# A change to a kernel

A Trainium2 kernel in raw Bass. Each change is traced through the code before it is run; then its result is given, and at the end why.

## The inputs

The reference program's inputs, by name, type and shape:

~~~text
L0_attn_x: float32 [2, 1024, 128]
L0_attn_ln_scale: float32 [128]
L0_attn_ln_bias: float32 [128]
L0_attn_wq: float32 [128, 128]
L0_attn_wk: float32 [128, 128]
L0_attn_wv: float32 [128, 128]
L0_ffn_gate_W: float32 [128, 8]
L0_ffn_W1: float32 [8, 128, 64]
L0_ffn_b1: float32 [8, 64]
L0_ffn_W2: float32 [8, 64, 128]
L0_ffn_b2: float32 [8, 128]
L0_ffn_Ws1: float32 [128, 64]
L0_ffn_bs1: float32 [64]
L0_ffn_Ws2: float32 [64, 128]
L0_ffn_bs2: float32 [128]
L0_ffn_route_scale: float32 []
L1_attn_Wq: float32 [128, 1024]
L1_attn_Wk: float32 [128, 512]
L1_attn_Wv: float32 [128, 512]
L1_attn_Wo: float32 [1024, 128]
L1_ffn_scale: float32 [128]
L1_ffn_gate_w: float32 [16, 128]
L1_ffn_gate_b: float32 [16]
L1_ffn_mlp1_w: float32 [16, 256, 128]
L1_ffn_mlp1_b: float32 [16, 256]
L1_ffn_mlp2_w: float32 [16, 128, 128]
L1_ffn_mlp2_b: float32 [16, 128]
~~~

## The kernel

This version passes the check below. Parts that the changes do not touch are left out, as marked.

~~~python
# ... lines 1 to 3 stand in the diff
F32 = mybir.dt.float32
BF16 = mybir.dt.bfloat16
F32R = mybir.dt.float32r
ALU = mybir.AluOpType
ACT = mybir.ActivationFunctionType
AX_X = mybir.AxisListType.X
P = 128
B, S, D = 2, 1024, 128
T = B * S
NT = T // P
TB = S // P
CH = 512
NCH = T // CH
H0, HD0 = 16, 8
NPAIR = B * H0 // 2
NST = 6 * HD0
SHIFTS = 2 * NST
# ... lines 21 to 24 left out
E1, K1, F1 = 16, 4, 128
ALPHA, LIMIT = 1.702, 7.0
LOW, HIGH = -3.0e38, 3.0e38
SCALE0 = 1.0 / 128.0 ** 0.5
def wait_from(engine, sem, count):
    if not isinstance(count, int) or count > 0:
        engine.wait_ge(sem, count)
class Tensors:
    pass
class Chain:
    def __init__(self, engine, sem):
        self.engine, self.sem, self.n = engine, sem, 0
    def after(self, instruction):
        self.n += 1
        instruction.then_inc(self.sem, 1)
        self.engine.wait_ge(self.sem, self.n)
class Moments:
    def __init__(self, sb, name):
        self.raw = sb(f"{name}_raw", [P, NT, 6])
        self.both = sb(f"{name}_both", [P, NT, 2])
        self.of_root = sb(f"{name}_of_root", [P, NT])
        self.root = sb(f"{name}_root", [P, NT])
        self.inverse = sb(f"{name}_inverse", [P, NT])
        self.mean, self.variance = self.both[:, :, 0], self.both[:, :, 1]
def find_moments(dve, chain, src, moments):
    for tile in range(NT):
        last = dve.bn_stats(moments.raw[:, tile, :], src[:, tile, :])
    chain.after(last)
    for tile in range(NT):
        last = dve.bn_aggr(moments.both[:, tile, :], moments.raw[:, tile, :])
    chain.after(last)
def normalise(dve, chain, dst, src, moments, eps, root_asked, root_given, turn, ready=None):
    find_moments(dve, chain, src, moments)
    dve.tensor_scalar(moments.of_root[:, :], moments.variance, eps, None, ALU.add).then_inc(root_asked, 1)
    dve.wait_ge(root_given, turn + 1)
    chain.after(dve.reciprocal(moments.inverse[:, :], moments.root[:, :]))
    for tile in range(NT):
        last = dve.tensor_scalar(dst[:, tile, :], src[:, tile, :], moments.both[:, tile, 0:1], moments.inverse[:, tile:tile + 1],
                                 ALU.subtract, ALU.mult)
        if ready is not None and tile % 4 == 3:
            last.then_inc(ready, 1)
    if ready is None:
        chain.after(last)
def take_root(act, moments, root_asked, root_given, turn):
    act.wait_ge(root_asked, turn + 1)
    act.activation(moments.root[:, :], moments.of_root[:, :], ACT.Sqrt).then_inc(root_given, 1)
def transpose_tiles(pe, dst_bank, src, identity, chunk):
    for c in range(CH // P):
        last = pe.transpose(dst_bank[:, c * P:(c + 1) * P], src[:, chunk * (CH // P) + c, :], identity)
    return last
STACKS = 4
def load_pair(sp, t, pair, stack, loaded):
    q_dram, k_dram = t.parts_dram
    for x in range(2):
        head = bass.ds(pair * (2 * HD0) + x * HD0, HD0)
        first = x * NST
        for part in range(3):
            rows = slice(first, first + (3 - part) * HD0)
# ... lines 83 to 85 left out
def layer0_project(nc, t, d):
    ctx = ExitStack()
    with ctx:
        def sb(name, shape, dt=F32):
            return ctx.enter_context(nc.sbuf_tensor(name, shape, dt))
        def sem(name):
            return ctx.enter_context(nc.semaphore(name))
        normedT = sb("l0_normedT", [P, T])
        moments = Moments(sb, "l0_token")
        first_inverse = sb("l0_first_inverse", [P, NT])
# ... lines 96 to 101 left out
        x_in, w_in = sem("x_in"), sem("w_in")
        dve_step, root_asked, root_given = sem("dve_step"), sem("root_asked"), sem("root_given")
        normed_ready, tr_ready, tr_out = sem("normed_ready"), sem("tr_ready"), sem("tr_out")
# ... lines 105 to 109 left out
        NW = 8
        with nc.Block() as block:
# ... lines 112 to 136 left out
            def _(pool):
# ... lines 138 to 142 left out
                for u in range(2 * NCH):
                    which, c, cols = unit(u)
# ... lines 145 to 149 left out
            def _(dve):
# ... lines 151 to 168 left out
                for u in range(2 * NCH):
                    which, c, cols = unit(u)
# ... lines 171 to 175 left out
                for c in range(NCH):
                    b, first = c // (NCH // B), c % (NCH // B) * 4
# ... lines 178 to 220 left out
MAX_LEAD = 22
PROB_STEPS = 4
def layer0_attention(nc, t):
    assert 20 <= MAX_LEAD <= 26 and MAX_LEAD % 2 == 0
    TILES = 2 * TB
    TURN_AT = (2 * TILES - MAX_LEAD) // 2 + 1
    ctx = ExitStack()
    with ctx:
        def sb(name, shape, dt=F32):
            return ctx.enter_context(nc.sbuf_tensor(name, shape, dt))
        def ps(name, shape):
            return ctx.enter_context(nc.psum_tensor(name, shape, F32))
        def sem(name):
            return ctx.enter_context(nc.semaphore(name))
# ... lines 235 to 238 left out
        inverse = sb("inverse", [P, 2, P // 8])
# ... lines 240 to 243 left out
        summed = ps("summed", [P, CH])
# ... lines 245 to 254 left out
        def each_pair(engine, body):
            body(0, 0)
            with engine.Fori(0, NPAIR // 4 - 1) as g:
                for s in range(1, 5):
                    body(g, s)
            for s in range(1, 4):
                body(NPAIR // 4 - 1, s)
# ... lines 262 to 278 left out
                def body(g, s):
                    if ahead(g, s, 1):
                        sp.wait_ge(shift_ready, g * 4 + (s + 2))
                        subtract((s + 1) % STACKS)
                    if ahead(g, s, 3):
                        if not first(g, s):
                            sp.wait_ge(score_ready, g * (4 * 32) + s * 32)
                        load_pair(sp, t, g * 4 + (s + 3), (s + 3) % STACKS, loaded[(s + 3) % STACKS])
# ... lines 287 to 362 left out
                def body(g, s):
                    for k in range(TB):
                        for j in range(4):
                            act.wait_ge(score_ready, g * (4 * 32) + (s * 32 + 4 * k + j + 1))
                            if j == 0 and (k >= PROB_STEPS or not first(g, s)):
                                act.wait_ge(used, g * (4 * TB) + (s * TB + k - PROB_STEPS + 1))
                            act.activation(probs[:, k % PROB_STEPS, j, :], score_bank[j % 2][:, :], ACT.Exp, scale=SCALE0).then_inc(prob_ready, 1)
                            if k == 0 and j == 1 and not first(g, s):
                                take(g, s - 1)
# ... lines 372 to 453 left out
        last = dve.max(out=top[:, tile, :], in_=padded[:, tile, 0:experts])
# ... lines 455 to 457 left out
        last = dve.match_replace(out=marked[:, tile, :], in_to_replace=wanted[:, tile, :],
                                 in_values=padded[:, tile, :], imm_value=HIGH)
# ... lines 460 to 466 left out
def layer0_mixture(nc, t, d):
    NP0 = E0 * F0 // P
    NU = NP0 + 1
# ... lines 470 to 472 left out
        def sb(name, shape, dt=F32):
            return ctx.enter_context(nc.sbuf_tensor(name, shape, dt))
        def ps(name, shape, dt=F32):
            return ctx.enter_context(nc.psum_tensor(name, shape, dt))
        def sem(name):
            return ctx.enter_context(nc.semaphore(name))
        normed = sb("m0_normed", [P, NT, D])
        inT = sb("m0_inT", [P, T])
        moments = Moments(sb, "m0_token")
        gate_w = sb("m0_gate_w", [P, E0])
        route = sb("m0_route", [P, 1])
        w1 = sb("m0_w1", [P, NP0, 2, F0])
        ws1 = sb("m0_ws1", [P, P])
        w2 = sb("m0_w2", [P, NP0, D])
        ws2 = sb("m0_ws2", [P, D])
        b1 = sb("m0_b1", [P, NU])
# ... lines 489 to 492 left out
        padded = sb("m0_padded", [P, NT, pad])
        marked = sb("m0_marked", [P, NT, pad])
        top, wanted = sb("m0_top", [P, NT, 8]), sb("m0_wanted", [P, NT, 8])
        weight = sb("m0_weight", [P, NT, E0])
        rest = sb("m0_rest", [P, NT, E0])
        total = sb("m0_total", [P, 2, NT])
        parts = sb("m0_parts", [P, NT, 3, E0], BF16)
        weightT = sb("m0_weightT", [3 * E0, T], BF16)
# ... lines 501 to 505 left out
        hid_bank = [ps(f"m0_hid{i}", [P, CH]) for i in range(2)]
        wgt_bank = [ps(f"m0_wgt{i}", [P, CH]) for i in range(2)]
        sum_bank, turn_bank = ps("m0_sum", [P, CH]), ps("m0_turn", [P, NT // 4, D])
        gate_bank = ps("m0_gate", [P, NT, E0])
        part_bank = ps("m0_part", [3 * E0, CH], BF16)
        w_in, dve_step, root_asked, root_given = sem("w_in"), sem("dve_step"), sem("root_asked"), sem("root_given")
        low_set, normed_ready, tr_ready, tr_out = sem("low_set"), sem("normed_ready"), sem("tr_ready"), sem("tr_out")
        gate_ready, prob_ready, cast_ready = sem("gate_ready"), sem("prob_ready"), sem("cast_ready")
        parts_ready, partT_ready, partT_out = sem("parts_ready"), sem("partT_ready"), sem("partT_out")
        hid_ready, act_ready, wgt_ready, weighed_ready = sem("hid_ready"), sem("act_ready"), sem("wgt_ready"), sem("weighed_ready")
        shared_used = sem("shared_used")
        sum_ready, out_ready, turn_ready, added = sem("sum_ready"), sem("out_ready"), sem("turn_ready"), sem("added")
        NW = 14
# ... lines 519 to 524 left out
        def is_first(c):
            return isinstance(c, int) and c == 0
        def is_last(c):
            return isinstance(c, int) and c == NCH - 1
# ... lines 529 to 623 left out
                def body(c):
                    if not is_first(c):
                        leave(c - 1)
                    if not is_last(c):
                        for j in range(NU):
                            activate(c + 1, j)
# ... lines 630 to 642 left out
                def up(c, j):
                    m = ORDER[j]
                    wait_from(pe, act_ready, c * NU + (j - 1 if j else 0))
                    w = w1[:, m, :, :].rearrange("p e f -> p (e f)") if m < NP0 else ws1[:, :]
                    pe.matmul(hid_bank[j % 2][:, :], w, inT[:, bass.ds(c * CH, CH)], start=True, stop=True).then_inc(hid_ready, 1)
# ... lines 648 to 694 left out
QB = 4
# ... lines 696 to 706 left out
    yield "use", tile
# ... lines 708 to 747 left out
def layer1_attention(nc, t, d):
    SLOTS = 4
    ctx = ExitStack()
    with ctx:
        def sb(name, shape, dt=F32):
            return ctx.enter_context(nc.sbuf_tensor(name, shape, dt))
        def ps(name, shape):
            return ctx.enter_context(nc.psum_tensor(name, shape, F32))
        def sem(name):
            return ctx.enter_context(nc.semaphore(name))
        normed = sb("a1_normed", [P, NT, D])
        moments = Moments(sb, "a1_token")
        inT = [sb(f"a1_inT{i}", [P, T], F32R) for i in range(2)]
# ... lines 761 to 773 left out
        weight = sb("a1_weight", [P, 4, QB])
        inverse = sb("a1_inverse", [P, 4, QB])
# ... lines 776 to 778 left out
        turn_bank = [ps(f"a1_turn{i}", [P, CH]) for i in range(2)]
# ... lines 780 to 782 left out
        dve_step, root_asked, root_given = sem("dve_step"), sem("root_asked"), sem("root_given")
        normed_ready, tr_ready, tr_out = sem("normed_ready"), sem("tr_ready"), sem("tr_out")
        tr_low, w_high, w_split = sem("tr_low"), sem("w_high"), sem("w_split")
        summed_ready, high_ready = sem("rotation_summed"), sem("rotation_high")
        w_in, wo_in, cast_ready = sem("w_in"), sem("wo_in"), sem("cast_ready")
# ... lines 788 to 793 left out
        heads_ready, out_ready, out_taken, added = sem("heads_ready"), sem("out_ready"), sem("out_taken"), sem("added")
# ... lines 795 to 863 left out
        def exponentiate(act, n):
            k, c = divmod(n, QB)
            act.activation(probs[:, k % 2, c, 0:row_width(n)], scores[n % 2][:, 0:row_width(n)], ACT.Exp,
                           bias=lowest[:, n % 8:n % 8 + 1], accum_out=weight[:, k % 4, c:c + 1]).then_inc(prob_ready, 1)
# ... lines 868 to 875 left out
        with nc.Block() as block:
# ... lines 877 to 893 left out
            def _(pool):
# ... lines 895 to 926 left out
                def body(g, last):
                    for what, n in attention_order(last):
# ... lines 929 to 932 left out
                        if what == "close":
                            b, _, half = BLOCKS[n]
                            xs = t.x[:, b * TB + half * QB:b * TB + half * QB + QB, :]
# ... lines 936 to 940 left out
            def _(dve):
# ... lines 942 to 945 left out
                for c in range(NCH):
                    cols = slice(c * CH, (c + 1) * CH)
# ... lines 948 to 979 left out
            def _(act):
# ... lines 981 to 994 left out
                def body(g, last):
                    for what, n in attention_order(last):
# ... lines 997 to 1003 left out
                        if what == "place" and n[1] >= NROT:
                            act.wait_ge(v_ready, from_one(copies(g, *n)))
                            act.activation(place_of(*n), proj_bank[:, :], ACT.Copy).then_inc(v_taken, 1)
# ... lines 1007 to 1011 left out
                        if what == "take":
                            act.wait_ge(used, from_one(g * NTURN + TURNED_BY[n]))
                            act.wait_ge(out_ready, from_one(g * NB + max(n - 1, 0)))
                            act.activation(headsT[:, n % 2, :], sum_bank[:, :], ACT.Copy).then_inc(heads_ready, 1)
                each_head(act, body)
            @block.tensor
            def _(pe):
                for s in (rot_ready, v_ready, score_ready, turn_ready, used, out_ready):
                    pe.sem_inc(s, 1)
                for c in range(NCH):
                    pe.wait_ge(normed_ready, c + 1)
                    transpose_tiles(pe, scores[c // 2][:, c % 2 * CH:(c % 2 + 1) * CH], normed, t.identity[:, :], c).then_inc(tr_ready, 1)
                pe.wait_ge(w_split, 1)
                pe.wait_ge(cast_ready, 2)
                for u in range(NPROJ):
                    if u < 2:
                        pe.wait_ge(tr_low, u + 1)
# ... lines 1029 to 1032 left out
                pe.wait_ge(tr_low, NCH)
# ... lines 1034 to 1039 left out
                def body(g, last):
                    for what, n in attention_order(last):
# ... lines 1042 to 1049 left out
                        if what == "project":
                            if n == (0, 0):
                                pe.wait_ge(w_split, g + 2)
# ... lines 1053 to 1059 left out
                        if what == "turn":
# ... lines 1061 to 1065 left out
                            for c in range(skipped(k, j) // P, QB):
                                last_turn = pe.transpose(turn_bank[m % 2][:, c * P:(c + 1) * P], probs[:, k % 2, c, j * P:(j + 1) * P], t.identity[:, :])
# ... lines 1068 to 1076 left out
                                      start=(j == 0), stop=(TURNED_BY[k] == m + 1)).then_inc(used, 1)
                        if what == "output":
                            pe.wait_ge(heads_ready, from_one(g * NB + (n + 1)))
                            if n == 0:
                                pe.wait_ge(wo_in, (g + 1) * 32)
                            for c in range(QB):
                                last_out = pe.matmul(proj_bank[:, c * P:(c + 1) * P], headsT[:, n % 2, c * P:(c + 1) * P],
# ... lines 1084 to 1092 stand in the diff
            return ctx.enter_context(nc.sbuf_tensor(name, shape, dt))
        def ps(name, shape, dt=F32):
            return ctx.enter_context(nc.psum_tensor(name, shape, dt))
# ... lines 1096 to 1339 stand in the diff
    with ctx:
        def sb(name, shape, dt=F32):
            return ctx.enter_context(nc.sbuf_tensor(name, shape, dt))
        t.x = sb("x", [P, NT, D])
        t.identity = sb("identity", [P, P])
        t.mask32 = sb("mask32", [P, P])
# ... lines 1346 to 1349 left out
        with ExitStack() as early:
            def early_sb(name, shape, dt=F32):
                return early.enter_context(nc.sbuf_tensor(name, shape, dt))
            t.normed0 = early_sb("normed0", [P, NT, D])
            t.affine0 = early_sb("affine0", [P, 2, D])
# ... lines 1355 to 1361 left out
def shape_constants():
    import numpy as np
# ... lines 1364 to 1367 left out
    cos, sin = np.cos(angle).T, np.sin(angle).T
    cos, sin = np.concatenate([cos, cos]), np.concatenate([-sin, sin])
    scale = f32(1.0) / np.sqrt(f32(D1))
    rope = np.stack([cos * scale, sin * scale, cos, sin]).astype(f32)
    spread0 = np.zeros((3, E0, E0 * F0 // P, P), f32)
    for e in range(E0):
        m, side = divmod(e, 2)
        spread0[:, e, m, side * F0:(side + 1) * F0] = 1.0
    later = np.triu(np.ones((P, P), bool), 1)
    return {"identity": np.eye(P, dtype=f32), "mask": np.where(later, f32(LOW), f32(0.0)).astype(f32),
            "rope": rope, "spread0": spread0.reshape(3 * E0, -1, P)}
def kernel(**inputs):
    import numpy as np
# ... lines 1381 to 1403 left out
~~~

## The check

Each version is built for the chip and then run in the instruction-level simulator with its race detector on. The run must end, and the outputs must be finite and agree with the reference within bounds. A version can fail by a data race, a semaphore race, a deadlock, NaN or inf, wrong values, a read of memory that it has not written, or a refusal by the build. The simulator fills memory that was never written with NaN and refuses most reads of bytes that still belong to an earlier tile.

## Change 1, to the kernel above

~~~diff
--- before.py
+++ after.py
@@ -1,3 +1,4 @@
+import math
 from contextlib import ExitStack
 import concourse.bass as bass
 from concourse import mybir
@@ -1084,9 +1085,17 @@
                                                      w_o[:, BLOCKS[n][1], :], start=True, stop=True)
                             last_out.then_inc(out_ready, 1)
                 each_head(pe, body)
+GLU_TOP = LIMIT / (1.0 + math.exp(-ALPHA * LIMIT))
 def layer1_mixture(nc, t, d, out):
     pad = E1 + 8 - K1
     SIDE = LIMIT + 1.0
+    UNITS = E1 + 1
+    N = NCH * UNITS
+    LOADED = 4
+    GROUPS = E1 // LOADED
+    QT = CH // P
+    OWN = 3
+    HID, DOWN, GATED = 3, 3, 4
     ctx = ExitStack()
     with ctx:
         def sb(name, shape, dt=F32):
@@ -1096,244 +1105,349 @@
         def sem(name):
             return ctx.enter_context(nc.semaphore(name))
         normed = sb("m1_normed", [P, NT, D])
-        layer_in = sb("m1_layer_in", [P, NT, D])
-        inT = sb("m1_inT", [P, T])
+        in_part = [sb(f"m1_inT{i}", [P, T], F32R) for i in range(2)]
         moments = Moments(sb, "m1_token")
         first_inverse = sb("m1_first_inverse", [P, NT])
+        second_root = sb("m1_second_root", [P, NT])
         scaleT = sb("m1_scaleT", [P, 1])
         gate_w, gate_b = sb("m1_gate_w", [P, E1]), sb("m1_gate_b", [P, E1])
-        w1 = [sb(f"m1_w1_{i}", [P, F1]) for i in range(2)]
-        w2 = [sb(f"m1_w2_{i}", [P, D]) for i in range(2)]
+        gate_part = [sb(f"m1_gate_part{i}", [P, E1], F32R) for i in range(2)]
+        w1 = sb("m1_w1", [P, E1, F1])
+        w1_part = [sb(f"m1_w1_part{i}", [P, E1, F1], F32R) for i in range(2)]
+        w2 = sb("m1_w2", [P, E1, D])
         b1, b2 = sb("m1_b1", [P, E1]), sb("m1_b2", [E1, D])
         padded = sb("m1_padded", [P, NT, pad])
         marked = sb("m1_marked", [P, NT, pad])
         top, wanted = sb("m1_top", [P, NT, 8]), sb("m1_wanted", [P, NT, 8])
-        weight = sb("m1_weight", [P, NT, E1])
-        powers = sb("m1_powers", [P, NT, E1])
+        weight, powers = sb("m1_weight", [P, NT, E1]), sb("m1_powers", [P, NT, E1])
+        side = sb("m1_side", [P, NT, E1])
         total = sb("m1_total", [P, 2, NT])
         weightT = sb("m1_weightT", [E1, T])
-        column = [sb(f"m1_column{i}", [P, NT, 1]) for i in range(2)]
-        linear, sigm = sb("m1_linear", [P, 4, CH]), sb("m1_sigm", [P, 4, CH])
-        gated = sb("m1_gated", [P, 4, CH])
-        scaled = sb("m1_scaled", [P, 2, 4, D])
-        AHEAD, AHEAD_LOW = 3, 4
-        hid_bank = [ps(f"m1_hid{i}", [P, CH]) for i in range(4)]
-        down_bank = [ps(f"m1_down{i}", [P, 4, D]) for i in range(2)]
-        spare_bank = [ps(f"m1_spare{i}", [P, CH]) for i in range(2)]
-        gate_bank = down_bank[0][:, 0:NT * E1 // D, :].rearrange("p k d -> p (k d)").rearrange("p (t e) -> p t e", e=E1)
+        gated = sb("m1_gated", [P, GATED, CH])
+        scaled = sb("m1_scaled", [P, 2, D])
+        hid_bank = [ps(f"m1_hid{i}", [P, CH]) for i in range(HID)]
+        down_bank = [ps(f"m1_down{i}", [P, QT, D]) for i in range(DOWN)]
+        turn_bank = ps("m1_turn", [P, CH])
+        gate_bank = ps("m1_gate", [P, NT, E1])
         w_in, dve_step, root_asked, root_given = sem("w_in"), sem("dve_step"), sem("root_asked"), sem("root_given")
-        low_set, normed_ready, tr_ready, tr_out = sem("low_set"), sem("normed_ready"), sem("tr_ready"), sem("tr_out")
-        input_ready, residual_ready = sem("input_ready"), sem("residual_ready")
-        gate_taken = sem("gate_taken")
-        gate_ready, exp_asked, exp_given, weight_ready = sem("gate_ready"), sem("exp_asked"), sem("exp_given"), sem("weight_ready")
-        wT_ready, wT_out, bias_ready, bias_added = sem("wT_ready"), sem("wT_out"), sem("bias_ready"), sem("bias_added")
-        up_in = [sem(f"up_in{i}") for i in range(2)]
-        down_in = [sem(f"down_in{i}") for i in range(2)]
-        column_ready = sem("column_ready")
-        hid_ready, linear_ready, sigm_ready, gated_ready = sem("hid_ready"), sem("linear_ready"), sem("sigm_ready"), sem("gated_ready")
-        down_ready, scaled_ready, added, stored = sem("down_ready"), sem("scaled_ready"), sem("added"), sem("stored")
+        up_in = [sem(f"up_in{i}") for i in range(GROUPS)]
+        down_in = [sem(f"down_in{i}") for i in range(GROUPS)]
+        low_set, gate_split, w_split = sem("low_set"), sem("gate_split"), sem("w_split")
+        normed_ready, tr_ready, tr_high, tr_low = sem("normed_ready"), sem("tr_ready"), sem("tr_high"), sem("tr_low")
+        residual_ready, gate_ready = sem("residual_ready"), sem("gate_ready")
+        exp_asked, exp_given, weight_ready = sem("exp_asked"), sem("exp_given"), sem("weight_ready")
+        wT_ready, wT_out = sem("wT_ready"), sem("wT_out")
+        hid_ready, glu_ready, clamped = sem("hid_ready"), sem("glu_ready"), sem("clamped")
+        down_ready, summed, scaled_ready, added = sem("down_ready"), sem("summed"), sem("scaled_ready"), sem("added")
+        stored = sem("stored")
         NW = 5
-        N = 2 * NCH
-        PAIRS = E1 // 2
-        def each_pair(engine, body):
-            body(0)
-            with engine.Fori(1, PAIRS - 1) as i:
-                body(i)
-            body(PAIRS - 1)
-        def is_last(i):
-            return isinstance(i, int) and i == PAIRS - 1
-        def is_first(i):
-            return isinstance(i, int) and i == 0
+        ROUTED = [slice(0, QT), slice(QT, NT)]
+        NORMALISE_AT, TURN_AT, LOWER_AT = {1: 1, 2: 2, 3: 3}, {3: 1, 5: 2, 7: 3}, {4: 1, 6: 2, 8: 3}
+        GATE_AT, ORDER_AT, MARK_AT, ASK_AT, WEIGH_AT = 9, 10, 11, 12, 13
+        RESIDUAL_AT, TURN_WEIGHT_AT = {12: 1, 14: 2, 15: 3}, {14: 1, 15: 2, 16: 3}
+        SPLIT_AT = {1: 2, 4: 3}
+        def expert(n):
+            return n // UNITS * E1 + min(n % UNITS, E1)
+        def unit_of(u):
+            return u // E1 * UNITS + u % E1
         with nc.Block() as block:
             @block.sync
             def _(sp):
                 def load(dst, src):
                     sp.dma_start(dst, src).then_inc(w_in, 16)
-                def load_up(e, par):
-                    sp.dma_start(w1[par][:, :], d["L1_ffn_mlp1_w"][bass.ds(e * P, P), :]).then_inc(up_in[par], 16)
-                def load_down(e, par):
-                    sp.dma_start(w2[par][:, :], d["L1_ffn_mlp2_w"][bass.ds(e * P, P), :]).then_inc(down_in[par], 16)
+                def load_up(g):
+                    rows = slice(g * LOADED * P, (g + 1) * LOADED * P)
+                    sp.dma_start(w1[:, g * LOADED:(g + 1) * LOADED, :],
+                                 d["L1_ffn_mlp1_w"][rows, :].rearrange("(e p) f -> p e f", p=P)).then_inc(up_in[g], 16)
+                def load_down(g):
+                    rows = slice(g * LOADED * P, (g + 1) * LOADED * P)
+                    sp.dma_start(w2[:, g * LOADED:(g + 1) * LOADED, :],
+                                 d["L1_ffn_mlp2_w"][rows, :].rearrange("(e p) f -> p e f", p=P)).then_inc(down_in[g], 16)
                 load(scaleT[:, :], d["L1_ffn_scale"].rearrange("(p a) -> p a", a=1))
                 load(gate_w[:, :], d["L1_ffn_gate_w"])
+                load_up(0)
                 load(gate_b[:, :], d["L1_ffn_gate_b"].partition_broadcast(P))
                 load(b1[:, :], d["L1_ffn_mlp1_b"])
                 load(b2[:, :], d["L1_ffn_mlp2_b"])
-                for par in range(2):
-                    load_up(par, par)
-                    load_down(par, par)
-                with sp.Fori(0, PAIRS - 1) as i:
-                    for par in range(2):
-                        sp.wait_ge(hid_ready, i * N + (par + 1) * NCH)
-                        load_up(i * 2 + (par + 2), par)
-                        sp.wait_ge(down_ready, i * N + (par + 1) * NCH)
-                        load_down(i * 2 + (par + 2), par)
+                load_down(0)
+                for g in range(1, GROUPS):
+                    load_up(g)
+                    load_down(g)
                 for c in range(NCH):
-                    sp.wait_ge(added, (E1 - 1) * NCH + c + 1)
+                    sp.wait_ge(summed, (c + 1) * UNITS * OWN)
+                    sp.wait_ge(added, (c + 1) * UNITS)
                     b, first = c // (NCH // B), c % (NCH // B) * CH
-                    sp.dma_start(out[b, first:first + CH, :].rearrange("(t p) d -> p t d", p=P), t.x[:, 4 * c:4 * c + 4, :]).then_inc(stored, 16)
+                    sp.dma_start(out[b, first:first + CH, :].rearrange("(t p) d -> p t d", p=P),
+                                 t.x[:, QT * c:QT * (c + 1), :]).then_inc(stored, 16)
                 sp.wait_ge(stored, 16 * NCH)
             @block.gpsimd
             def _(pool):
                 pool.memset(padded[:, :, E1:pad], LOW).then_inc(low_set, 1)
                 pool.memset(wanted[:, :, K1:8], LOW).then_inc(low_set, 1)
-                pool.wait_ge(input_ready, NCH)
-                pool.tensor_tensor(t.x[:, :, :], t.x[:, :, :], layer_in[:, :, :], ALU.add).then_inc(residual_ready, 1)
-                def body(i):
-                    for n in range(N):
-                        pool.wait_ge(sigm_ready, i * N + (n + 1))
-                        wait_from(pool, down_ready, i * N + (n - 3))
-                        pool.tensor_tensor(gated[:, n % 4, :], linear[:, n % 4, :], sigm[:, n % 4, :], ALU.mult).then_inc(gated_ready, 1)
-                each_pair(pool, body)
+                pool.wait_ge(w_in, 16 * NW)
+                pool.tensor_copy(gate_part[0][:, :], gate_w[:, :]).then_inc(gate_split, 1)
+                pool.wait_ge(gate_split, 1)
+                pool.tensor_tensor(gate_part[1][:, :], gate_w[:, :], gate_part[0][:, :].bitcast(F32), ALU.subtract).then_inc(gate_split, 1)
+                def split_up(g):
+                    of = slice(g * LOADED, (g + 1) * LOADED)
+                    pool.wait_ge(up_in[g], 16)
+                    pool.tensor_copy(w1_part[0][:, of, :], w1[:, of, :]).then_inc(w_split, 1)
+                    pool.wait_ge(w_split, 2 * g + 1)
+                    pool.tensor_tensor(w1_part[1][:, of, :], w1[:, of, :], w1_part[0][:, of, :].bitcast(F32), ALU.subtract).then_inc(w_split, 1)
+                def clamp(u):
+                    pool.wait_ge(glu_ready, u + 1)
+                    pool.tensor_scalar(gated[:, u % GATED, :], gated[:, u % GATED, :], GLU_TOP, None, ALU.min).then_inc(clamped, 1)
+                split_up(0)
+                split_up(1)
+                clamp(0)
+                for n in range(N):
+                    c, e = divmod(n, UNITS)
+                    if c == 0 and e in SPLIT_AT:
+                        split_up(SPLIT_AT[e])
+                    if e < E1 and expert(n) + 1 < NCH * E1:
+                        clamp(expert(n) + 1)
+                    if e == 0:
+                        pool.wait_ge(residual_ready, c + 1)
+                    else:
+                        pool.wait_ge(added, n)
+                    pool.wait_ge(scaled_ready, n + 1)
+                    xs = t.x[:, QT * c + OWN, :]
+                    pool.tensor_tensor(xs, xs, scaled[:, n % 2, :], ALU.add).then_inc(added, 1)
             @block.vector
             def _(dve):
                 chain = Chain(dve, dve_step)
-                find_moments(dve, chain, t.x, moments)
-                dve.tensor_scalar(moments.of_root[:, :], moments.variance, 1e-5, None, ALU.add).then_inc(root_asked, 1)
-                dve.wait_ge(root_given, 1)
-                chain.after(dve.reciprocal(first_inverse[:, :], moments.root[:, :]))
-                chain.after(dve.tensor_tensor(moments.of_root[:, :], first_inverse[:, :], first_inverse[:, :], ALU.mult))
-                chain.after(dve.tensor_tensor(moments.of_root[:, :], moments.of_root[:, :], moments.variance, ALU.mult))
-                dve.tensor_scalar(moments.of_root[:, :], moments.of_root[:, :], 1e-5, None, ALU.add).then_inc(root_asked, 1)
-                dve.wait_ge(root_given, 2)
-                chain.after(dve.reciprocal(moments.inverse[:, :], moments.root[:, :]))
-                chain.after(dve.tensor_tensor(moments.inverse[:, :], moments.inverse[:, :], first_inverse[:, :], ALU.mult))
-                for dst, inverse, ready in ((normed, moments.inverse, normed_ready), (layer_in, first_inverse, input_ready)):
-                    for tile in range(NT):
-                        last = dve.tensor_scalar(dst[:, tile, :], t.x[:, tile, :], moments.both[:, tile, 0:1], inverse[:, tile:tile + 1],
-                                                 ALU.subtract, ALU.mult)
-                        if tile % 4 == 3:
-                            last.then_inc(ready, 1)
-                def lower(i, n):
-                    dve.wait_ge(hid_ready, i * N + (n + 1))
-                    wait_from(dve, gated_ready, i * N + (n - 3))
-                    dve.tensor_scalar(linear[:, n % 4, :], hid_bank[n % 4][:, :], b1[:, bass.ds(i * 2 + n // NCH, 1)], LIMIT,
-                                      ALU.add, ALU.min).then_inc(linear_ready, 1)
-                def fetch(i, par):
-                    dve.tensor_scalar(column[par][:, :, :], weight[:, :, bass.ds(i * 2 + par, 1)], SIDE, None, ALU.mult).then_inc(column_ready, 1)
+                def find(r):
+                    tiles = range(ROUTED[r].start, ROUTED[r].stop)
+                    of = ROUTED[r]
+                    for tile in tiles:
+                        last = dve.bn_stats(moments.raw[:, tile, :], t.x[:, tile, :])
+                    chain.after(last)
+                    for tile in tiles:
+                        last = dve.bn_aggr(moments.both[:, tile, :], moments.raw[:, tile, :])
+                    chain.after(last)
+                    dve.tensor_scalar(moments.of_root[:, of], moments.variance[:, of], 1e-5, None, ALU.add).then_inc(root_asked, 1)
+                    dve.wait_ge(root_given, 2 * r + 1)
+                    chain.after(dve.reciprocal(first_inverse[:, of], moments.root[:, of]))
+                    chain.after(dve.tensor_tensor(moments.of_root[:, of], first_inverse[:, of], first_inverse[:, of], ALU.mult))
+                    chain.after(dve.tensor_tensor(moments.of_root[:, of], moments.of_root[:, of], moments.variance[:, of], ALU.mult))
+                    dve.tensor_scalar(moments.of_root[:, of], moments.of_root[:, of], 1e-5, None, ALU.add).then_inc(root_asked, 1)
+                    dve.wait_ge(root_given, 2 * r + 2)
+                    chain.after(dve.reciprocal(moments.inverse[:, of], second_root[:, of]))
+                    chain.after(dve.tensor_tensor(moments.inverse[:, of], moments.inverse[:, of], first_inverse[:, of], ALU.mult))
+                def normalise_chunk(c):
+                    for tile in range(QT * c, QT * (c + 1)):
+                        last = dve.tensor_scalar(normed[:, tile, :], t.x[:, tile, :], moments.both[:, tile, 0:1],
+                                                 moments.inverse[:, tile:tile + 1], ALU.subtract, ALU.mult)
+                    last.then_inc(normed_ready, 1)
+                def lower(c):
+                    cols = slice(c * CH, (c + 1) * CH)
+                    dve.wait_ge(tr_high, c + 1)
+                    dve.scalar_tensor_tensor(out=in_part[1][:, cols], in0=turn_bank[:, :], scalar=scaleT[:, 0:1],
+                                             in1=in_part[0][:, cols].bitcast(F32), op0=ALU.mult, op1=ALU.subtract).then_inc(tr_low, 1)
+                def order_experts(r):
+                    of = ROUTED[r]
+                    count = of.stop - of.start
+                    dve.wait_ge(gate_ready, r + 1)
+                    chain.after(dve.tensor_tensor(padded[:, of, 0:E1], gate_bank[:, of, :],
+                                                  gate_b[:, :].unsqueeze(1).broadcast_to([P, count, E1]), ALU.add))
+                    for tile in range(of.start, of.stop):
+                        last = dve.max(out=top[:, tile, :], in_=padded[:, tile, 0:E1])
+                    chain.after(last)
+                    chain.after(dve.tensor_copy(wanted[:, of, 0:K1], top[:, of, 0:K1]))
+                def mark_experts(r):
+                    of = ROUTED[r]
+                    for tile in range(of.start, of.stop):
+                        last = dve.match_replace(out=marked[:, tile, :], in_to_replace=wanted[:, tile, :],
+                                                 in_values=padded[:, tile, :], imm_value=HIGH)
+                    chain.after(last)
+                def ask_powers(r):
+                    of = ROUTED[r]
+                    count = of.stop - of.start
+                    dve.tensor_tensor(weight[:, of, :], padded[:, of, 0:E1],
+                                      top[:, of, 0].unsqueeze(2).broadcast_to([P, count, E1]), ALU.subtract).then_inc(exp_asked, 1)
+                    chain.after(dve.tensor_scalar(marked[:, of, 0:E1], marked[:, of, 0:E1], HIGH, None, ALU.is_equal))
+                def weigh(r):
+                    of = ROUTED[r]
+                    count = of.stop - of.start
+                    dve.wait_ge(exp_given, r + 1)
+                    chain.after(dve.tensor_tensor(weight[:, of, :], powers[:, of, :], marked[:, of, 0:E1], ALU.mult))
+                    chain.after(dve.reduce_sum(total[:, 0, of], weight[:, of, :], AX_X))
+                    chain.after(dve.reciprocal(total[:, 1, of], total[:, 0, of]))
+                    chain.after(dve.tensor_tensor(weight[:, of, :], weight[:, of, :],
+                                                  total[:, 1, of].unsqueeze(2).broadcast_to([P, count, E1]), ALU.mult))
+                    last = dve.tensor_scalar(side[:, of, :], weight[:, of, :], SIDE, None, ALU.mult)
+                    last.then_inc(weight_ready, 1)
+                    dve.wait_ge(weight_ready, r + 1)
+                def add_input(c):
+                    for tile in range(QT * c, QT * (c + 1)):
+                        last = dve.scalar_tensor_tensor(out=t.x[:, tile, :], in0=normed[:, tile, :], scalar=second_root[:, tile:tile + 1],
+                                                        in1=t.x[:, tile, :], op0=ALU.mult, op1=ALU.add)
+                    last.then_inc(residual_ready, 1)
+                def sum_up(n):
+                    c, e = divmod(n, UNITS)
+                    dve.wait_ge(down_ready, n + 1)
+                    if e == 0:
+                        dve.wait_ge(residual_ready, c + 1)
+                    for k in range(OWN):
+                        tile = QT * c + k
+                        if e:
+                            dve.wait_ge(summed, OWN * (n - 1) + k + 1)
+                        scale = side[:, tile, e:e + 1] if e < E1 else 1.0
+                        dve.scalar_tensor_tensor(out=t.x[:, tile, :], in0=down_bank[n % DOWN][:, k, :], scalar=scale,
+                                                 in1=t.x[:, tile, :], op0=ALU.mult, op1=ALU.add).then_inc(summed, 1)
+                find(0)
+                normalise_chunk(0)
                 dve.wait_ge(w_in, 16 * NW)
-                for n in range(AHEAD_LOW):
-                    lower(0, n)
+                lower(0)
                 dve.wait_ge(low_set, 2)
-                dve.wait_ge(gate_ready, 1)
-                dve.tensor_tensor(padded[:, :, 0:E1], gate_bank, gate_b[:, :].unsqueeze(1).broadcast_to([P, NT, E1]),
-                                  ALU.add).then_inc(gate_taken, 1)
-                dve.wait_ge(gate_taken, 1)
-                choose(dve, chain, padded, E1, K1, top, wanted, marked)
-                dve.tensor_tensor(weight[:, :, :], padded[:, :, 0:E1], top[:, :, 0].unsqueeze(2).broadcast_to([P, NT, E1]),
-                                  ALU.subtract).then_inc(exp_asked, 1)
-                dve.wait_ge(exp_given, 1)
-                chain.after(dve.tensor_tensor(weight[:, :, :], powers[:, :, :], marked[:, :, 0:E1], ALU.mult))
-                chain.after(dve.reduce_sum(total[:, 0, :], weight[:, :, :], AX_X))
-                chain.after(dve.reciprocal(total[:, 1, :], total[:, 0, :]))
-                dve.tensor_tensor(weight[:, :, :], weight[:, :, :], total[:, 1, :].unsqueeze(2).broadcast_to([P, NT, E1]),
-                                  ALU.mult).then_inc(weight_ready, 1)
-                dve.wait_ge(weight_ready, 1)
-                for par in range(2):
-                    fetch(0, par)
-                dve.wait_ge(residual_ready, 1)
-                def body(i):
-                    for n in range(N):
-                        if n + AHEAD_LOW < N or not is_last(i):
-                            lower(i, n + AHEAD_LOW)
-                        if is_first(i) and n >= N - NCH:
-                            c = n - (N - NCH)
-                            xs = t.x[:, 4 * c:4 * c + 4, :]
-                            dve.wait_ge(bias_ready, c + 1)
-                            dve.wait_ge(added, n - NCH + 1)
-                            dve.tensor_tensor(xs, spare_bank[c % 2][:, :].rearrange("p (t d) -> p t d", d=D), xs, ALU.add).then_inc(bias_added, 1)
-                            dve.wait_ge(bias_added, c + 1)
-                        c = n % NCH
-                        xs = t.x[:, 4 * c:4 * c + 4, :]
-                        dve.wait_ge(scaled_ready, i * N + (n + 1))
-                        wait_from(dve, added, i * N + (n + 1 - NCH))
-                        dve.tensor_tensor(xs, xs, scaled[:, n % 2, :, :], ALU.add).then_inc(added, 1)
-                        if n in (NCH - 1, N - 1) and not is_last(i):
-                            fetch(i + 1, n // NCH)
-                each_pair(dve, body)
+                order_experts(0)
+                mark_experts(0)
+                ask_powers(0)
+                find(1)
+                weigh(0)
+                add_input(0)
+                for n in range(N):
+                    sum_up(n)
+                    if n in NORMALISE_AT:
+                        normalise_chunk(NORMALISE_AT[n])
+                    if n in LOWER_AT:
+                        lower(LOWER_AT[n])
+                    if n == ORDER_AT:
+                        order_experts(1)
+                    if n == MARK_AT:
+                        mark_experts(1)
+                    if n == ASK_AT:
+                        ask_powers(1)
+                    if n == WEIGH_AT:
+                        weigh(1)
+                    if n in RESIDUAL_AT:
+                        add_input(RESIDUAL_AT[n])
             @block.scalar
             def _(act):
-                take_root(act, moments, root_asked, root_given, 0)
-                take_root(act, moments, root_asked, root_given, 1)
+                def roots(r):
+                    of = ROUTED[r]
+                    act.wait_ge(root_asked, 2 * r + 1)
+                    act.activation(moments.root[:, of], moments.of_root[:, of], ACT.Sqrt).then_inc(root_given, 1)
+                    act.wait_ge(root_asked, 2 * r + 2)
+                    act.activation(second_root[:, of], moments.of_root[:, of], ACT.Sqrt).then_inc(root_given, 1)
+                def raise_in(c):
+                    act.wait_ge(tr_ready, c + 1)
+                    act.activation(in_part[0][:, c * CH:(c + 1) * CH], turn_bank[:, :], ACT.Copy, scale=scaleT[:, 0:1]).then_inc(tr_high, 1)
+                def exponentiate(r):
+                    of = ROUTED[r]
+                    act.wait_ge(exp_asked, r + 1)
+                    act.activation(powers[:, of, :], weight[:, of, :], ACT.Exp).then_inc(exp_given, 1)
+                def take_weight(c):
+                    act.wait_ge(wT_ready, c + 1)
+                    act.activation(weightT[:, c * CH:(c + 1) * CH], turn_bank[0:E1, :], ACT.Copy).then_inc(wT_out, 1)
+                def glu(u):
+                    act.wait_ge(hid_ready, u + 1)
+                    if u >= GATED:
+                        act.wait_ge(down_ready, unit_of(u - GATED) + 1)
+                    act.activation(gated[:, u % GATED, :], hid_bank[u % HID][:, :], ACT.Gelu_apprx_sigmoid,
+                                   bias=b1[:, u % E1:u % E1 + 1]).then_inc(glu_ready, 1)
+                roots(0)
                 act.wait_ge(w_in, 16 * NW)
-                for c in range(NCH):
-                    act.wait_ge(tr_ready, c + 1)
-                    act.activation(inT[:, c * CH:(c + 1) * CH], spare_bank[c % 2][:, :], ACT.Copy, scale=scaleT[:, 0:1]).then_inc(tr_out, 1)
-                def sigmoid(i, n):
-                    act.wait_ge(linear_ready, i * N + (n + 1))
-                    wait_from(act, gated_ready, i * N + (n - 3))
-                    act.activation(sigm[:, n % 4, :], linear[:, n % 4, :], ACT.Sigmoid, scale=ALPHA).then_inc(sigm_ready, 1)
-                for n in range(AHEAD):
-                    sigmoid(0, n)
-                act.wait_ge(exp_asked, 1)
-                act.activation(powers[:, :, :], weight[:, :, :], ACT.Exp).then_inc(exp_given, 1)
-                def body(i):
-                    for n in range(N):
-                        if n + AHEAD < N or not is_last(i):
-                            sigmoid(i, n + AHEAD)
-                        if is_first(i) and n >= N - NCH:
-                            c = n - (N - NCH)
-                            act.wait_ge(wT_ready, c + 1)
-                            act.activation(weightT[:, c * CH:(c + 1) * CH], spare_bank[c % 2][0:E1, :], ACT.Copy).then_inc(wT_out, 1)
-                        act.wait_ge(down_ready, i * N + (n + 1))
-                        act.wait_ge(column_ready, i * 2 + (n // NCH + 1))
-                        wait_from(act, added, i * N + (n - 1))
-                        for k in range(4):
-                            tile = n % NCH * 4 + k
-                            last = act.activation(scaled[:, n % 2, k, :], down_bank[n % 2][:, k, :], ACT.Copy,
-                                                  scale=column[n // NCH][:, tile, :])
-                        last.then_inc(scaled_ready, 1)
-                each_pair(act, body)
+                raise_in(0)
+                exponentiate(0)
+                roots(1)
+                glu(0)
+                glu(1)
+                take_weight(0)
+                act.wait_ge(weight_ready, 1)
+                for n in range(N):
+                    c, e = divmod(n, UNITS)
+                    if e < E1 and expert(n) + 2 < NCH * E1:
+                        glu(expert(n) + 2)
+                    if n in TURN_AT:
+                        raise_in(TURN_AT[n])
+                    if n == ASK_AT:
+                        exponentiate(1)
+                    if n in TURN_WEIGHT_AT:
+                        take_weight(TURN_WEIGHT_AT[n])
+                    if n == UNITS:
+                        act.wait_ge(weight_ready, 2)
+                    act.wait_ge(down_ready, n + 1)
+                    if n >= 2:
+                        act.wait_ge(added, n - 1)
+                    scale = side[:, QT * c + OWN, e:e + 1] if e < E1 else 1.0
+                    act.activation(scaled[:, n % 2, :], down_bank[n % DOWN][:, OWN, :], ACT.Copy, scale=scale).then_inc(scaled_ready, 1)
             @block.tensor
             def _(pe):
-                for c in range(NCH):
+                def turn_in(c):
                     pe.wait_ge(normed_ready, c + 1)
+                    if c == 1:
+                        pe.wait_ge(wT_out, 1)
                     if c >= 2:
-                        pe.wait_ge(tr_out, c - 1)
-                    transpose_tiles(pe, spare_bank[c % 2], normed, t.identity[:, :], c).then_inc(tr_ready, 1)
+                        pe.wait_ge(tr_low, c)
+                    transpose_tiles(pe, turn_bank, normed, t.identity[:, :], c).then_inc(tr_ready, 1)
+                def gate(r):
+                    pe.wait_ge(tr_high, ROUTED[r].stop // QT)
+                    pe.wait_ge(tr_low, ROUTED[r].stop // QT)
+                    for tile in range(ROUTED[r].start, ROUTED[r].stop):
+                        cols = slice(tile * P, (tile + 1) * P)
+                        pe.matmul(gate_bank[:, tile, :], in_part[0][:, cols], gate_part[0][:, :], start=True, stop=False)
+                        pe.matmul(gate_bank[:, tile, :], in_part[0][:, cols], gate_part[1][:, :], start=False, stop=False)
+                        last = pe.matmul(gate_bank[:, tile, :], in_part[1][:, cols], gate_part[0][:, :], start=False, stop=True)
+                    last.then_inc(gate_ready, 1)
+                def turn_weight(c):
+                    pe.wait_ge(weight_ready, 1 if c == 0 else 2)
+                    if c == 1:
+                        pe.wait_ge(tr_low, NCH)
+                    if c >= 2:
+                        pe.wait_ge(wT_out, c)
+                    for k in range(QT):
+                        last = pe.transpose(turn_bank[0:E1, k * P:(k + 1) * P], weight[:, QT * c + k, :], t.identity[:, :])
+                    last.then_inc(wT_ready, 1)
+                def up(u):
+                    c, e = divmod(u, E1)
+                    cols = slice(c * CH, (c + 1) * CH)
+                    if c == 0 and e % LOADED == 0:
+                        pe.wait_ge(w_split, 2 * (e // LOADED + 1))
+                    if e == 0:
+                        pe.wait_ge(tr_low, c + 1)
+                    if u >= HID:
+                        pe.wait_ge(glu_ready, u - HID + 1)
+                    bank = hid_bank[u % HID]
+                    pe.matmul(bank[:, :], w1_part[0][:, e, :], in_part[0][:, cols], start=True, stop=False)
+                    pe.matmul(bank[:, :], w1_part[1][:, e, :], in_part[0][:, cols], start=False, stop=False)
+                    pe.matmul(bank[:, :], w1_part[0][:, e, :], in_part[1][:, cols], start=False, stop=True).then_inc(hid_ready, 1)
+                def down(n):
+                    c, e = divmod(n, UNITS)
+                    if n >= DOWN:
+                        pe.wait_ge(summed, OWN * (n - DOWN + 1))
+                        pe.wait_ge(scaled_ready, n - DOWN + 1)
+                    if e < E1:
+                        if c == 0 and e % LOADED == 0:
+                            pe.wait_ge(down_in[e // LOADED], 16)
+                        pe.wait_ge(clamped, expert(n) + 1)
+                    else:
+                        pe.wait_ge(wT_out, c + 1)
+                    for k in reversed(range(QT)):
+                        if e < E1:
+                            left, right = gated[:, expert(n) % GATED, k * P:(k + 1) * P], w2[:, e, :]
+                        else:
+                            left, right = weightT[:, (QT * c + k) * P:(QT * c + k + 1) * P], b2[:, :]
+                        last = pe.matmul(down_bank[n % DOWN][:, k, :], left, right, start=True, stop=True)
+                    last.then_inc(down_ready, 1)
+                turn_in(0)
+                pe.wait_ge(gate_split, 2)
+                gate(0)
                 pe.wait_ge(w_in, 16 * NW)
-                def up(i, n):
-                    par, c = n // NCH % 2, n % NCH
-                    if c == 0:
-                        pe.wait_ge(up_in[par], i * 16 + (n // N + 1) * 16)
-                    if is_first(i) and n < NCH:
-                        pe.wait_ge(tr_out, c + 1)
-                    wait_from(pe, linear_ready, i * N + (n - 3))
-                    pe.matmul(hid_bank[n % 4][:, :], w1[par][:, :], inT[:, c * CH:(c + 1) * CH], start=True, stop=True).then_inc(hid_ready, 1)
-                for n in range(AHEAD):
-                    up(0, n)
-                pe.wait_ge(tr_out, NCH)
-                for tile in range(NT):
-                    last = pe.matmul(gate_bank[:, tile, :], inT[:, tile * P:(tile + 1) * P], gate_w[:, :], start=True, stop=True)
-                last.then_inc(gate_ready, 1)
-                def body(i):
-                    for n in range(N):
-                        if n + AHEAD < N or not is_last(i):
-                            up(i, n + AHEAD)
-                        par = n // NCH
-                        if is_first(i) and n >= N - NCH:
-                            c = n - (N - NCH)
-                            pe.wait_ge(weight_ready, 1)
-                            if c >= 2:
-                                pe.wait_ge(bias_added, c - 1)
-                            for k in range(4):
-                                last = pe.transpose(spare_bank[c % 2][0:E1, k * P:(k + 1) * P], weight[:, 4 * c + k, :], t.identity[:, :])
-                            last.then_inc(wT_ready, 1)
-                        if n % NCH == 0:
-                            pe.wait_ge(down_in[par], i * 16 + 16)
-                        if is_first(i) and n == 0:
-                            pe.wait_ge(gate_taken, 1)
-                        pe.wait_ge(gated_ready, i * N + (n + 1))
-                        wait_from(pe, scaled_ready, i * N + (n - 1))
-                        for k in range(4):
-                            last = pe.matmul(down_bank[n % 2][:, k, :], gated[:, n % 4, k * P:(k + 1) * P], w2[par][:, :], start=True, stop=True)
-                        last.then_inc(down_ready, 1)
-                        if is_first(i) and n >= N - NCH:
-                            pe.wait_ge(wT_out, c + 1)
-                            for k in range(4):
-                                last = pe.matmul(spare_bank[c % 2][:, k * P:(k + 1) * P], weightT[:, (4 * c + k) * P:(4 * c + k + 1) * P],
-                                                 b2[:, :], start=True, stop=True)
-                            last.then_inc(bias_ready, 1)
-                each_pair(pe, body)
+                up(0)
+                up(1)
+                turn_weight(0)
+                for n in range(N):
+                    c, e = divmod(n, UNITS)
+                    if e < E1 and expert(n) + 2 < NCH * E1:
+                        up(expert(n) + 2)
+                    if n in TURN_AT:
+                        turn_in(TURN_AT[n])
+                    if n == GATE_AT:
+                        gate(1)
+                    if n in TURN_WEIGHT_AT:
+                        turn_weight(TURN_WEIGHT_AT[n])
+                    down(n)
 def two_layers(nc, d, out):
     t = Tensors()
     ctx = ExitStack()
~~~

### Trace

1. The diff, in order:
   - Header: `import math` and `GLU_TOP`.
   - Constants: `UNITS`=17, `N`=68, `LOADED`=4, `GROUPS`=4, `OWN`=3, `HID`=`DOWN`=3, `GATED`=4.
   - SBUF: F32R pairs for input, gate and w1; whole `w1` and `w2`; `side`, `second_root`; smaller `gated` and `scaled`; no `layer_in`.
   - PSUM: three `hid_bank`, three `down_bank`, `turn_bank`, `gate_bank`.
   - Semaphores renamed: `tr_high`, `tr_low`, `glu_ready`, `clamped`, `summed` and others.
   - SP: grouped loads, stores per chunk.
   - Pool: splits, clamps, adds of tile 3.
   - DVE: routing in two parts, residual, adds of tiles 0 to 2.
   - ACT: roots, high parts, Gelu, scaled tile 3.
   - PE: transposes, three-term matmuls, down units.

2. Header and mathematics. Is the clamp after the activation equal to the one before? x·sigmoid(1.702x) rises for positive x and stays below `GLU_TOP` for negative x, so `min(f(x), f(7))` equals `f(min(x,7))`. The Trainium skill's ScalarE page names a gelu_apprx_sigmoid set. `math` and `LIMIT` exist before use. The values agree.

3. Space. PSUM holds 3+3+1 full banks plus a gate tile of 16·16·4 = 1024 bytes in the eighth. Among the larger SBUF tiles are x 8, normed 8, in_part 16, w1 with its parts 24, w2 8, weightT 8 and gated 8 KiB, far below the limit.

4. SP loads. Five `load` calls add 80 to `w_in`, and waiters ask `16 * NW` = 80. Each `up_in[g]` and `down_in[g]` has one DMA and a wait of 16. No partial count is used. Rows `(e p) f -> p e f` put expert e at `w1[:, e, :]`.

5. Pool splits. `gate_part[0]` is followed by a wait for 1 before it is read. `split_up(g)` waits `w_split >= 2*g+1` before reading its high part. PE waits 2, 4, 6, 8 at experts 0, 4, 8, 12. Experts 8 and 12 are issued at PE n=6 and n=10; Pool splits groups 2 and 3 at n=1 and n=4. Those waits can be met.

6. DVE `find`. For r=0 it waits `root_given` 1 and 2, for r=1 3 and 4. `of_root` is rewritten only after ACT has read it. ACT runs `roots(1)` after `exponentiate(0)`, and DVE asks in that order. Could `add_input(0)` read stale `normed`? `lower(0)` waits `tr_high`, which needs `tr_ready`, which needs `normed_ready`, so that chain closes it. `normed * second_root` is (x−mean)·first_inverse, the former residual.

7. `turn_bank` reuse. `turn_weight(0)` follows `gate(0)`, which waited `tr_low` 1. `turn_in(1)` waits `wT_out` 1; `turn_in(2)` and `turn_in(3)` wait `tr_low` 2 and 3. `turn_weight(1)` waits `tr_low` 4, and the later two wait `wT_out` 2 and 3. DVE `lower(c)` waits `tr_high` c+1, so ACT's and DVE's reads of this bank do not overlap.

8. `gate_bank`. Does `start=True` harm another tile's partial sum? Each tile's three matmuls finish before the next tile starts, and the Trainium skill's PSUM page says that the flag clears bits, not data. `gate(1)` waits `tr_low` 4, after DVE took the first part.

9. Hidden ring. `up(3)` waits `glu_ready` 1 and writes bank 0. `glu(4)` waits `down_ready` 1 before reusing slot 0. `glu(16)` waits `unit_of(12)+1` = 13. The last, `glu(63)`, waits `unit_of(59)+1` = 63: u=59 is c=3, e=11, unit 62. At n=14 PE issues `up(16)`, at n=16 none, at n=17 `up(18)`. Pool clamps u before `down` waits `clamped` u+1. The ring is ordered.

10. Is there a cycle near n=12? ACT at n=12 waits `exp_asked` 2, which DVE gives after `sum_up(12)`. That needs `down_ready` 13; `down(12)` needs `clamped` 13, from Pool's n=11 iteration, whose clamp comes before its add. `glu(12)` was issued at ACT n=10. `weigh(1)` at 13 gives `weight_ready` 2 before PE's `turn_weight(1)` at 14. `gate(1)` at 9 has `lower(3)` from 8. No cycle appears.

11. Residual and sums. Pool and DVE take disjoint tiles of `t.x`, and both wait `residual_ready` c+1 at e=0. For n=1, DVE waits `summed` 1, 2, 3 in turn. `scaled[:, n % 2]` is rewritten after `added` n−1. The final store waits `summed` 204 and `added` 68. Each byte of SBUF has an order.

12. `down_bank`. A tile is `[P, 4, 128]` F32, 4·128·4 = 2048 bytes, exactly one bank. PE writes k=3,2,1,0 and only `last.then_inc(down_ready, 1)` announces it. DVE in `sum_up(n)` does `dve.wait_ge(down_ready, n + 1)` and reads `down_bank[n % DOWN][:, k, :]` for k=0,1,2. ACT does `act.wait_ge(down_ready, n + 1)` and reads `down_bank[n % DOWN][:, OWN, :]`, k=3. Does anything put one before the other?
    - n=0: DVE adds only `residual_ready` 1, which its own engine raised; ACT adds nothing. Both are released by `down_ready` 1 and read bank 0, partitions 0 to 127.
    - n=5: DVE waits `summed` 13 and on; ACT waits `added` 4. Neither names the other's read of unit 5.
    - n=67: DVE waits `down_ready` 68 and `summed` 199 and on; ACT waits `down_ready` 68 and `added` 66. Both read bank 67 % 3 = 1.

13. Do disjoint columns or pure reads excuse it? The PSUM page says no: ScalarE reads with VectorE reads of one bank and quadrant raise `PSUM_COLLISION`, disjoint columns included. The old code had ACT alone evacuate `down_bank`. PE's rewrite is guarded by both `summed` and `scaled_ready`, so only this pair stays open.

14. Weighing. Arithmetic, counts, slots and space close. The unordered ACT and DVE reads of one down bank recur in all 68 units, from the first. The expected result is a PSUM bank conflict. The doubt is whether the race detector treats two reads as a conflict; if it does not, the remaining steps point to a pass.

Verdict before the run: it fails with a data race (chance of passing: 46 in 100).

### Result

The version failed with a data race.

~~~text
PsumBankConflict: PSUM bank conflict (core 0): DVE READ(m1_down0) and the earlier Activation READ(m1_down0) both use PSUM bank 3, partitions 0-31, and nothing orders them: the earlier instruction is Activation instruction #958 and engine DVE is only synchronized with Activation instructions through #954.
Prior Instruction I-10749 : ACT Activation wait:S[down_ready]>=1 out=[dt.float32@m1_scaled_set:[[256, 128], [1, 128]]] in=[dt.float32@m1_down0_set+384:[[512, 128], [1, 128]], 0, dt.float32@m1_side_set+48:[[256, 128], [1, 1]], 0] func=ActivationFunctionType.Copy  update:S[scaled_ready]++1
Current Instruction I-10183 : DVE TensorScalarPtr wait:S[residual_ready]>=1 out=[dt.float32@x_set:[[2048, 128], [1, 128]]] in=[dt.float32@m1_down0_set:[[512, 128], [1, 128]], dt.float32@m1_side_set:[[256, 128], [1, 1]], dt.float32@x_set:[[2048, 128], [1, 128]]] op0=AluOpType.mult reverse0=False op1=AluOpType.add reverse1=False apply_transpose=False is_tensor_scalar_addr=False is_scalar_tensor_tensor=True is_tensor_tensor_scan=False negate_second_output=False  update:S[summed]++1
~~~

## Trying a fix

Steps 12 and 13 found this fault. The message is their n=0 case: ACT's read of `m1_down0` at offset 384 (k=3) waits `down_ready` 1, DVE's read waits `residual_ready` 1, and neither is ordered against the other in PSUM bank 3, partitions 0-31.

~~~diff
--- before.py
+++ after.py
@@ -1371,4 +1371,5 @@
                     if n >= 2:
                         act.wait_ge(added, n - 1)
+                    act.wait_ge(summed, OWN * (n + 1))
                     scale = side[:, QT * c + OWN, e:e + 1] if e < E1 else 1.0
                     act.activation(scaled[:, n % 2, :], down_bank[n % DOWN][:, OWN, :], ACT.Copy, scale=scale).then_inc(scaled_ready, 1)
~~~

ACT now reads unit n only after DVE's three reads of it, up to `summed` 204 at n=67. PE still waits for both readers. The reverse order would deadlock at n=12, where ACT's `exponentiate(1)` waits for `exp_asked` 2 after `sum_up(12)`. In this order, `sum_up(n)` needs no `scaled_ready` above n-2. The remaining risk is a hidden fault in later units, or the values of the new activation. Chance of passing: 84 in 100.

The patched version passed the check.

The run bears out the one added wait on `summed`: it cures the fault, though the patched version was not run on a chip. It gives up the overlap of ACT's and DVE's reads of a unit. Ordering them in `sum_up` instead would need the n=12 cycle broken first. The forecast's "needs no `scaled_ready` above n-2" is false: `down(n)` can need Pool's clamp in trip n-1, which follows its add for n-2 and thus `scaled_ready` n-1. No cycle follows.

## Why change 1 failed

Two engines that read one PSUM bank and quadrant conflict, even at disjoint columns, and one producer increment that releases both readers gives them no order. The rule comes from the message and the Trainium skill's PSUM page.

Before the change, ACT alone read the down results of the units. DVE's one read in `down_bank[0]`, through `gate_bank`, ended before PE passed `gate_taken` 1.

On a chip, overlapping reads would end with status 1004 and can return wrong data.

The trace in hindsight. The verdict before the run was right, and step 12 decided it, with step 13 supplying the rule. Step 1 is false in "smaller `gated` and `scaled`": `gated` is `[P, 4, CH]` before and `[P, GATED, CH]` with `GATED` 4 after; only `scaled` shrinks. Step 13 is false in "The old code had ACT alone evacuate `down_bank`": old `gate_bank` was a view of `down_bank[0]`, which DVE also read, and PE waited for `gate_taken` before its first down write there. Step 14 is false in "recur in all 68 units": at n=12 ACT runs `exponentiate(1)` before its read of the unit and waits there for `exp_asked` 2, which DVE gives only after `sum_up(12)`, so the reads of unit 12 were already ordered. The result settles step 14's doubt: the race detector does object to two reads. The pass of the patched version bears out steps 2 and 10, on the clamp and on the absence of a cycle in the change.

To carry over. When a change splits the reading of one PSUM bank and quadrant between ScalarE and VectorE, check that one engine's reads wait on the other's completion, even for disjoint columns; a shared producer semaphore gives no such order. Then recheck for cycles the new wait creates.
